# A change to a kernel

A Trainium2 kernel in raw Bass. Each change is traced through the code before it is run; then its result is given, and at the end why.

## The inputs

From the reference program:

~~~python
kernel_name = 'mk_metaformer_d1_conv_nhwc256_r2_9c6d52'
~~~

The reference program's inputs, by name, type and shape:

~~~text
x: float32 [1, 256, 64, 128]
L0_conv_protein_pair: float32 [1, 256, 256, 64]
L0_conv_compound_pair: float32 [1, 64, 64, 64]
L0_conv_z_mask: float32 [1, 256, 64, 1]
L0_conv_ln_w: float32 [128]
L0_conv_ln_b: float32 [128]
L0_conv_lnc_w: float32 [64]
L0_conv_lnc_b: float32 [64]
L0_conv_gate_w: float32 [128, 64]
L0_conv_gate_b: float32 [64]
L0_conv_lin_w: float32 [128, 64]
L0_conv_lin_b: float32 [64]
L0_conv_eg_w: float32 [128, 128]
L0_conv_eg_b: float32 [128]
L0_conv_as_w: float32 [64, 128]
L0_conv_as_b: float32 [128]
L0_ffn_Wr: float32 [128, 8]
L0_ffn_br: float32 [8]
L0_ffn_ln_g: float32 [8, 128]
L0_ffn_ln_b: float32 [8, 128]
L0_ffn_W1: float32 [8, 128, 512]
L0_ffn_b1: float32 [8, 512]
L0_ffn_W2: float32 [8, 512, 128]
L0_ffn_b2: float32 [8, 128]
~~~

## The kernel

This version passes the check below. Parts that the changes do not touch are left out, as marked.

~~~python
import numpy as np
import concourse.bass as bass
from concourse import mybir
from contextlib import ExitStack
f32 = mybir.dt.float32
bf16 = mybir.dt.bfloat16
ALU = mybir.AluOpType
ACT = mybir.ActivationFunctionType
AX = mybir.AxisListType
P = 128
NP, NC, E, C = 256, 64, 128, 64
IC = NP // P
TG = 4
GROUPS = IC * NC // TG
GH = GROUPS // IC
XB = 4
# ... lines 17 to 33 stand in the diff
BATCHES = ((0, 0, NC), (1, 0, SPLIT), (1, SPLIT, NC))
AHEAD = 7
BIG = 3.0e38
f16 = mybir.dt.float16
i32 = mybir.dt.int32
u32 = mybir.dt.uint32
def pipeline(eng, count, unroll, stages, depth=2, before=None, after=None):
    longest = max(max(lag) if isinstance(lag, tuple) else lag for lag, _ in stages)
    peel = -(-(longest + depth) // unroll)
    def step(n, u, top):
        for lag, stage in stages:
            if isinstance(lag, tuple):
                at_work = [not isinstance(n, int) or 0 <= n - l < top for l in lag]
                if any(at_work):
                    stage(n, u, at_work)
                continue
            if isinstance(n, int) and not 0 <= n - lag < top:
                continue
            stage(n - lag, (u - lag) % unroll)
    for n in range(peel * unroll):
        if before and n % unroll == 0:
            before(n)
        step(n, n % unroll, count)
    if after:
        assert after[0] >= count - 1
    with eng.Fori(peel, count // unroll) as t:
        if before:
            before(t * unroll)
        for u in range(unroll):
            step(t * unroll + u, u, count)
    if after and after[0] == count - 1:
        after[1]()
    for n in range(count, count + longest):
        if before and n % unroll == 0:
            before(n)
        step(n, n % unroll, count)
        if after and after[0] == n:
            after[1]()
def wait_reuse(eng, sem, n, depth, base=0):
    if isinstance(n, int) and n < depth:
        if base:
# ... lines 75 to 82 stand in the diff
        def sem(name):
            return ctx.enter_context(nc.semaphore(name))
        PPb = sb("PPb", [P, P, IC * C])
        AB = sb("AB", [P, IC, C, NC])
# ... lines 87 to 90 left out
        rows = sb("rows", [P, NC, ROW])
        xr = rows[:, :, :].rearrange("p j r -> p (j r)")[:, 0:XS * TG * E].rearrange("p (s t e) -> p s t e", s=XS, t=TG)
        work = sb("work", [P, 5632])
# ... lines 94 to 120 left out
        ident = Wr_ident[:, NE:]
# ... lines 122 to 131 left out
        xk = ABTf[:, 0:2048].rearrange("p (s t e) -> p s t e", s=4, t=TG)
# ... lines 133 to 168 stand in the diff
        W1s = flat[:, 8192:12288].rearrange("p (e h) -> p e h", e=NE)
        W2s = flat[:, 12288:16384].rearrange("p (e k d) -> p e k d", e=NE, k=HC)
        b1r = CPz[0:1, :, :].rearrange("p c j -> p (c j)")
        ABf = AB[:, :, :, :].rearrange("p h c j -> p (h c j)")
# ... lines 173 to 196 stand in the diff
            "w_loaded u_loaded v_setup p_setup t_setup cp_loaded cp_done "
# ... lines 198 to 200 left out
            "x1T_psum x1T_copied x1_kept logit_psum logit_done "
# ... lines 202 to 208 stand in the diff
        g_loaded = [sem(f"g_loaded{u}") for u in range(4)]
        pp_loaded = [sem(f"pp_loaded{u}") for u in range(IC)]
# ... lines 211 to 219 stand in the diff
        block = ctx.enter_context(nc.Block())
        x3 = x.rearrange("o (p h) j e -> (o h) p j e", p=P)
        g4 = g_dram.rearrange("p (n q) -> p n q", n=GROUPS)
        NW, NV = 8, 9
        out_rows = out.rearrange("o i j e -> (o i j) e")
        @block.sync
        def _(sp):
# ... lines 227 to 231 left out
            def load_x(n, u):
                wait_reuse(sp, s.x_normP, n, XS)
                wait_reuse(sp, s.x_normA, n, XS)
                sp.dma_start(xr[:, u, :, :].rearrange("p t e -> p (t e)"),
                             xg[bass.ds(n // GH, 1), :, bass.ds(n % GH, 1), :].rearrange("h p n q -> p (h n q)")).then_inc(x_loaded[u], 16)
# ... lines 237 to 239 left out
                if u % 4 == 0:
                    for q in range(2):
                        sp.dma_start(CPraw[q * C:(q + 1) * C, bass.ds(n * 2, 8), :],
# ... lines 243 to 249 stand in the diff
                        sp.wait_ge(g_stored[v], 16 * (GROUPS // 4))
                else:
                    sp.wait_ge(s.tail_done, 1)
                sp.wait_ge(s.blk_done, 8 * (h + 1))
                def load_gates(n, u):
                    wait_reuse(sp, s.x1_kept, n, 4, GH * h)
                    wait_reuse(sp, s.x1T_psum, n, 4, GH * h)
                    sp.dma_start(gr[:, u, :, :].rearrange("p t e -> p (t e)"),
                                 g4[:, bass.ds(n + GH * h, 1), :].rearrange("p a q -> p (a q)")).then_inc(g_loaded[u], 16)
                    sp.dma_start(xk[:, u, :, :].rearrange("p t e -> p (t e)"),
                                 xg[h:h + 1, :, bass.ds(n, 1), :].rearrange("h p n q -> p (h n q)")).then_inc(g_loaded[u], 16)
# ... lines 261 to 264 left out
            sp.dma_start(W1s, W1.rearrange("e d h -> d e h")).then_inc(fw_loaded, 16)
            sp.dma_start(W2s, W2.rearrange("e (k p) d -> p e k d", p=P)).then_inc(fw_loaded, 16)
            sp.dma_start(b1r, b1.rearrange("(o e) d -> o (e d)", o=1)).then_inc(fw_loaded, 16)
# ... lines 268 to 282 stand in the diff
            sp.wait_ge(s.tbl_done, 1)
# ... lines 284 to 304 stand in the diff
            pool.memset(allone[:, :], 1.0).then_inc(s.p_setup, 1)
            pool.memset(meanw[:, :], 1.0 / P).then_inc(s.p_setup, 1)
            pool.memset(run[:, :], 0.0).then_inc(s.p_setup, 1)
            pool.wait_ge(s.p_setup, 10)
            pool.affine_select(out=ident[:, :], in_=ident[:, :], compare_op=ALU.not_equal, fill=1.0,
                               base=0, pattern=[[-1, P]], channel_multiplier=1).then_inc(s.p_setup, 1)
            pool.tensor_copy(K8[:, :], K8i).then_inc(s.p_setup, 1)
            pool.tensor_copy(IG[:, :], IGi[:, :]).then_inc(s.p_setup, 1)
            pool.tensor_copy(tau[:, :], taui[:, :]).then_inc(s.p_setup, 1)
            pool.affine_select(out=tri[:, :], in_=tri[:, :], compare_op=ALU.is_ge, fill=0.0,
                               base=-1, pattern=[[1, P]], channel_multiplier=-1).then_inc(s.p_setup, 1)
# ... lines 316 to 336 left out
            for h in range(IC):
# ... lines 338 to 355 left out
                def scatter(j0, j1):
                    for j in range(j0, j1):
                        pool.indirect_dma_start(row_dram, bass.IndirectOffsetOnAxis(ap=idx[:, j:j + 1], axis=0),
                                                rows[:, j, :], None).then_inc(scattered, 16)
                if h == 0:
                    pipeline(pool, GH, 2, [((0, X1LAG), power)])
                    pool.wait_ge(s.tail, 12)
                    set_keep(0)
                else:
                    for g in range(AHEAD):
                        move_rows(g)
# ... lines 367 to 372 stand in the diff
                            move_rows(AHEAD + i // 2)
                        if i == GH:
                            pool.wait_ge(s.tail_done, 2)
                        if i >= GH:
# ... lines 377 to 410 stand in the diff
            row = lambda a: a.rearrange("(o n) -> o n", o=1)
            with nc.allow_non_contiguous_dma(reason="vectors of weights"):
# ... lines 413 to 430 left out
            def norm_x(n, u):
# ... lines 432 to 435 left out
                for t in (2, 3):
                    c = u % XB * TG + t
                    i = act.activation(zh[:, u % 2, t, :], xr[:, u, t, :], ACT.Identity, bias=xsh[:, v, c:c + 1],
                                       scale=xrs[:, v, c:c + 1])
# ... lines 440 to 465 left out
            for h in range(IC):
# ... lines 467 to 501 left out
                def weights(b):
                    _, j0, j1 = BATCHES[b]
# ... lines 504 to 511 left out
                if h:
# ... lines 513 to 518 left out
                    act.activation(gbT, ps[7][:, 0:2 * NE], ACT.Copy).then_inc(s.gb_kept, 1)
                    act.wait_ge(s.gb_kept, 1)
                    for e in range(NE):
                        a = act.activation(Am[:, e, :], ident[:, :], ACT.Identity, bias=gbT[:, NE + e:NE + e + 1], scale=gbT[:, e:e + 1])
                    a.then_inc(s.am_done, 1)
                weights(2 * h)
# ... lines 525 to 547 stand in the diff
            def stat_x(b):
# ... lines 549 to 618 left out
            for n in range(GROUPS + 2):
# ... lines 620 to 624 left out
                    dve.memset(CPz[:, :, :], 0.0).then_inc(s.v_setup, 1)
# ... lines 626 to 632 stand in the diff
            def choose(b):
                h, j0, j1 = BATCHES[b]
                nj, c = j1 - j0, choices[b]
                tails = [TAIL * b]
                def tail(i):
                    i.then_inc(s.tail, 1)
                    tails[0] += 1
                    dve.wait_ge(s.tail, tails[0])
                over = lambda a, shape: a.rearrange("p (t o) -> p t o", o=1).broadcast_to(shape)
# ... lines 642 to 649 left out
                for r in range(2):
# ... lines 651 to 654 left out
                    if r == 0:
                        tail(dve.tensor_tensor(c.oh, k8, bc(c.m12[:, S1, :]), ALU.is_equal))
                        tail(dve.scalar_tensor_tensor(L[:, j0:j1, :], c.oh, -BIG, L[:, j0:j1, :], ALU.mult, ALU.add))
                dve.tensor_tensor(c.m12[:, DL, :], c.m12[:, M2, :], c.m12[:, M1, :], ALU.subtract)
# ... lines 659 to 673 stand in the diff
                tail(dve.tensor_copy(tot[:, :], c.rank[:, :, nj - 1:nj].rearrange("p g o -> p (g o)")))
                dve.tensor_scalar(c.base, IG[:, :], float(CAP), -1.0, ALU.mult, ALU.add)
                sh, dv = (rows[:, j0:j1, q:q + 1].rearrange("p j o -> p (j o)") for q in (SH, RS))
                tail(dve.tensor_tensor(sh, sh, dv, ALU.mult))
                dve.tensor_tensor(c.base, c.base, run[:, :], ALU.add)
# ... lines 679 to 695 stand in the diff
            for h in range(IC):
# ... lines 697 to 734 left out
                def deviations(i, u, at_work):
# ... lines 736 to 739 left out
                    if at_work[1]:
                        at = bass.ds((i - X1LAG - 1) * TG, TG)
# ... lines 742 to 756 left out
                def gate_b(n, u4):
# ... lines 758 to 762 left out
                    dve.tensor_tensor(gr[:, u4, :, :], gr[:, u4, :, :], xk[:, u4, :, :], ALU.add).then_inc(s.x1_done, 1)
# ... lines 764 to 767 left out
            def step(i):
# ... lines 769 to 801 stand in the diff
                fs[0] += 1
# ... lines 803 to 812 left out
            for r in range(3):
                fstep(dve.tensor_copy(b2p[:, r, :], b2s))
                if r < 2:
# ... lines 816 to 847 stand in the diff
            pe.wait_ge(s.v_setup, 2)
# ... lines 849 to 871 left out
                i.then_inc(s.proj_done, 1)
# ... lines 873 to 881 stand in the diff
                        pe.wait_ge(s.blk_done, 8 * h)
# ... lines 883 to 944 left out
                    pe.wait_ge(s.gb_kept, 1)
# ... lines 946 to 952 stand in the diff
            for e in range(NE):
# ... lines 954 to 956 left out
                pe.matmul(ps[e % 4][:, :], mean16, b1r[:, e * H:(e + 1) * H], start=False, stop=True).then_inc(s.ft_setup, 1)
# ... lines 958 to 1011 stand in the diff
    nc = bacc.Bacc("TRN2", target_bir_lowering=False, num_devices=1)
    arrays, args = {}, []
    for name in INS:
# ... lines 1015 to 1026 stand in the diff
    + ["L0_ffn_" + n for n in "Wr br ln_g ln_b W1 b1 W2 b2".split()]
~~~

## The check

Each version is built for the chip and then run in the instruction-level simulator with its race detector on. The run must end, and the outputs must be finite and agree with the reference within bounds. A version can fail by a data race, a semaphore race, a deadlock, NaN or inf, wrong values, a read of memory that it has not written, or a refusal by the build. The simulator fills memory that was never written with NaN and refuses most reads of bytes that still belong to an earlier tile.

## Change 1, to the kernel above

~~~diff
--- before.py
+++ after.py
@@ -17,17 +17,21 @@
 XS = 16
 NE, D, H = 8, 128, 512
 HC = H // P
-NPAIR = NE * (NE - 1) // 2
+NL = NE - 1
+NG = 2 * NL
 N = NP * NC
 RB = 2
 TR = RB * P
 CAP = N + TR
 CT = CAP // TR
-RING = 4
-TILES = -(-((N + NPAIR * (TR - 1)) // TR) // RING) * RING
+RING = 10
+TP = -(-((N + NL * (TR - 1)) // TR) // RING) * RING
+ROWS = NL * CAP + TR
 SCALE = 16.0
 ROW = D + 8
-R1, RS, SH, WLO, WHI, TOK = range(D, D + 6)
+R1, RS, SH, WLO, WHI, TOK, POS = range(D, D + 7)
+XN = ROW
+ROW2 = ROW + D
 X1LAG = 4
 STEPS = GH + X1LAG
 SPLIT = 28
@@ -75,8 +79,28 @@
             eng.wait_ge(sem, base)
         return
     eng.wait_ge(sem, n + (base - depth + 1))
+def two_lists(eng, stages, before=None):
+    longest = max(lag for lag, _ in stages)
+    assert longest + 2 <= RING and TP % RING == 0
+    def fixed(t0, t1):
+        for t in range(t0, t1):
+            if before and t % RING == 0:
+                before(t)
+            for lag, stage in stages:
+                n = t - lag
+                if 0 <= n < 2 * TP:
+                    stage(n, n % RING, n // RING, n // TP)
+    fixed(0, RING)
+    for p in range(2):
+        with eng.Fori(p * TP // RING + 1, (p + 1) * TP // RING) as i:
+            if before:
+                before(i * RING)
+            for v in range(RING):
+                for lag, stage in stages:
+                    stage(i * RING + (v - lag), (v - lag) % RING, i + (v - lag) // RING, p)
+        fixed((p + 1) * TP, (p + 1) * TP + (longest if p else RING))
 def build(nc, x, pp, cp, z_mask, ln_w, ln_b, lnc_w, lnc_b, gate_w, gate_b, lin_w, lin_b, eg_w, eg_b,
-          as_w, as_b, Wr, br, ffn_g, ffn_b, W1, b1, W2, b2, pairs, out, g_dram, row_dram):
+          as_w, as_b, Wr, br, ffn_g, ffn_b, W1, b1, W2, b2, out, g_dram, row_dram, row2_dram):
     with ExitStack() as ctx:
         def sb(name, shape, dt=f32):
             return ctx.enter_context(nc.sbuf_tensor(name, shape, dt))
@@ -133,36 +157,35 @@
         L = work[:, 3072:3584].rearrange("p (j e) -> p j e", e=NE)
         M1, M2, S1, S2, DL, LT, PA, PB, PT, PID = range(10)
         idx = sb("idx", [P, NC], u32)
-        tot = sb("tot", [P, NPAIR], bf16)
-        run = sb("run", [P, NPAIR])
-        IG = sb("IG", [P, NPAIR])
-        IGi = work[:, 5568:5568 + NPAIR].bitcast(i32)
-        pairT = sb("pairT", [P, 2, NPAIR])
+        tot = sb("tot", [P, NG], bf16)
+        run = sb("run", [P, NG])
+        IG = sb("IG", [P, NG])
+        IGi = work[:, 5568:5568 + NG].bitcast(i32)
         tri = sb("tri", [P, P], bf16)
         allone = sb("allone", [P, P], bf16)
         meanw = sb("meanw", [P, P])
-        pad = work[:, 1536:1536 + RB * ROW].rearrange("p (b r) -> p b r", b=RB)
         tokid = sb("tokid", [P, IC, NC], i32)
         tau = sb("tau", [P, 1])
         taui = work[:, 5608:5609].bitcast(i32)
-        nti = work[:, 0:2 * NPAIR].bitcast(i32).rearrange("p (v g) -> p v g", v=2)
-        ntf = work[:, 64:64 + 8 * NPAIR].rearrange("p (v g) -> p v g", v=8)
+        nti = work[:, 0:2 * NG].bitcast(i32).rearrange("p (v g) -> p v g", v=2)
+        ntf = work[:, 64:64 + 8 * NG].rearrange("p (v g) -> p v g", v=8)
         Q = work[:, 320:328]
         gbM = sb("gbM", [2 * NE, 2 * NE])
-        TAIL, FSTEPS = 27, 16
-        first_row = work[0:1, 512:512 + P].bitcast(i32)
-        experts = work[0:1, 768:768 + 2 * P + 4].bitcast(i32).rearrange("p (n v) -> p n v", v=2)
+        TAIL, FSTEPS = 25, 16
+        EL = 4
+        first_row = work[0:1, 512:512 + 2 * TP].bitcast(i32)
+        experts = work[0:1, 768:768 + EL + 2 * TP + RING].bitcast(i32)
         class Choice:
             def __init__(self, space, nj, eqs, oh, rank, ohp, keep, m12, base):
                 def take(start, size):
                     return space[:, start:start + size]
                 self.eqs = take(eqs, NE * nj).rearrange("p (j e) -> p j e", e=NE)
                 self.oh = take(oh, NE * nj).rearrange("p (j e) -> p j e", e=NE)
-                self.rank = take(rank, NPAIR * nj).rearrange("p (g j) -> p g j", g=NPAIR)
-                self.ohp = take(ohp, NPAIR * nj // 2).bitcast(bf16).rearrange("p (g j) -> p g j", g=NPAIR)
-                self.keep = take(keep, NPAIR * nj // 2).bitcast(bf16).rearrange("p (g j) -> p g j", g=NPAIR)
+                self.rank = take(rank, NG * nj).rearrange("p (g j) -> p g j", g=NG)
+                self.ohp = take(ohp, NG * nj // 2).bitcast(bf16).rearrange("p (g j) -> p g j", g=NG)
+                self.keep = take(keep, NG * nj // 2).bitcast(bf16).rearrange("p (g j) -> p g j", g=NG)
                 self.m12 = take(m12, 10 * nj).rearrange("p (v j) -> p v j", v=10)
-                self.base = take(base, NPAIR)
+                self.base = take(base, NG)
         flat = PPb[:, :, :].rearrange("p a b -> p (a b)")
         W1h = flat[:, 0:4096].bitcast(f16).rearrange("p (e r h) -> p e r h", e=NE, r=2)
         W2h = flat[:, 4096:8192].bitcast(f16).rearrange("p (e r k d) -> p e r k d", e=NE, r=2, k=HC)
@@ -173,24 +196,25 @@
         b2s = ABf[0:1, 0:NE * D]
         b2p = ABf[0:1, 1024:2560].bitcast(bf16).rearrange("p (r n) -> p r n", r=3)
         b2K = ABf[:, 2560:3072].bitcast(bf16)
-        nk = NPAIR * SPLIT // 2
+        nk = NG * SPLIT // 2
         at = 4480 + 2 * NE * SPLIT
         choices = [Choice(work, NC, 0, 512, 1024, 2816, 3712, 4608, 5376),
                    Choice(ABf, SPLIT, 4480, 4480 + NE * SPLIT, at, at + 2 * nk, at + 3 * nk, at + 4 * nk, at + 4 * nk + 10 * SPLIT),
                    Choice(work, NC - SPLIT, 0, 512, 1024, 2816, 3712, 4608, 5376)]
-        at += 4 * nk + 10 * SPLIT + NPAIR
-        choices[2].keep = ABf[:, at:at + NPAIR * (NC - SPLIT) // 2].bitcast(bf16).rearrange("p (g j) -> p g j", g=NPAIR)
+        at += 4 * nk + 10 * SPLIT + NG
+        choices[2].keep = ABf[:, at:at + NG * (NC - SPLIT) // 2].bitcast(bf16).rearrange("p (g j) -> p g j", g=NG)
+        at += NG * (NC - SPLIT) // 2
+        pad = ABf[:, at:at + RB * ROW2].rearrange("p (b r) -> p b r", b=RB)
+        assert at + RB * ROW2 <= IC * C * NC
         gbn = ABf[0:2 * NE, 3072:3200]
         gbT = ABf[:, 3200:3216]
         Am = ABf[:, 3328:4352].rearrange("p (e m) -> p e m", e=NE)
         Hf = ABf[:, 0:2 * RB * H].rearrange("p (e q h) -> p e q h", e=2, q=2)
-        Hp = ABf[:, 4096:8192].bitcast(f16).rearrange("p (s r k t) -> p s r k t", s=4, r=2, k=HC)
+        Hp = rows[:, :, :].rearrange("p j r -> p (j r)")[:, 0:RING // 2 * 2 * H].bitcast(f16).rearrange(
+            "p (s r k t) -> p s r k t", s=RING // 2, r=2, k=HC)
         Bf = B[:, :, :].rearrange("p j c -> p (j c)")
-        Rw = Bf[:, 0:RING * RB * ROW].rearrange("p (s b r) -> p s b r", s=RING, b=RB)
-        xn = Bf[:, 1088:2112].rearrange("p (s b d) -> p s b d", s=RING, b=RB)
-        xTp = Bf[:, 2112:2624].bitcast(f16).rearrange("p (s r t) -> p s r t", s=2, r=2)
-        acc = Bf[:, 2624:3648].rearrange("p (s b d) -> p s b d", s=RING, b=RB)
-        token = Bf[:, 3648:3648 + RING * RB].bitcast(u32).rearrange("p (s b) -> p s b", s=RING)
+        xTp = Bf[:, 0:RING // 2 * TR].bitcast(f16).rearrange("p (s r t) -> p s r t", s=RING // 2, r=2)
+        Rw = flat[:, 8192:8192 + RING * RB * ROW2].rearrange("p (s b r) -> p s b r", s=RING, b=RB)
         mean16 = ABf[0:1, 4352:4480]
         ps = [ctx.enter_context(nc.psum_tensor(f"ps{i}", [P, 512], f32)) for i in range(8)]
         S = {n: sem(n) for n in (
@@ -202,7 +226,7 @@
             "rs_kept tail w_given rank_psum keep_set tail_done "
             "table Q_done tbl_psum cnt_done tbl_done pads_out pad_set "
             "gbM_step f_step ft_setup gb_kept am_done w1_high w2_high b3f_dma "
-            "norm_next token_next store_next token_kept xn_done xT_psum xT_hi xT_lo y_first y_done".split())}
+            "store_next xn_done xT_psum xT_hi xT_lo y_psum y_done".split())}
         s = type("S", (), S)
         x_loaded = [sem(f"x_loaded{u}") for u in range(XS)]
         g_stored = [sem(f"g_stored{u}") for u in range(4)]
@@ -211,9 +235,7 @@
         moved = [sem(f"moved{u}") for u in range(4)]
         scattered = sem("scattered")
         fw_loaded = sem("fw_loaded")
-        h_psum, h_done = ([sem(f"{name}{q}") for q in range(4)] for name in ("h_psum", "h_done"))
-        h_parts = [sem(f"h_parts{q}") for q in range(4)]
-        y_psum = [sem(f"y_psum{e}") for e in range(2)]
+        h_psum, h_done, h_parts = ([sem(f"{name}{q}") for q in range(2)] for name in ("h_psum", "h_done", "h_parts"))
         r_loaded = [sem(f"r_loaded{u}") for u in range(RING)]
         o_stored = [sem(f"o_stored{u}") for u in range(RING)]
         HB = (2, 3, 6, 7)
@@ -243,7 +265,6 @@
                                      cpv[:, bass.ds(n * 2, 8), :]).then_inc(s.cp_loaded, 16)
             for n in range(GROUPS):
                 load_x(n, n % XS)
-            sp.dma_start(pairT[:, :, :], pairs.rearrange("(o r) g -> o r g", o=1).broadcast_to([P, 2, NPAIR])).then_inc(s.cp_loaded, 16)
             for h in range(IC):
                 if h == 0:
                     for v in range(4):
@@ -268,15 +289,17 @@
             sp.dma_start(gbn[0:NE, :], ffn_g).then_inc(fw_loaded, 16)
             sp.dma_start(gbn[NE:, :], ffn_b).then_inc(fw_loaded, 16)
             sp.dma_start(b2s, b2.rearrange("(o e) d -> o (e d)", o=1)).then_inc(fw_loaded, 16)
-            sp.wait_ge(s.pad_set, 3)
-            sp.dma_start(row_dram[NPAIR * CAP:NPAIR * CAP + TR, :].rearrange("(p b) r -> p b r", b=RB), pad).then_inc(s.pads_out, 16)
+            sp.wait_ge(s.pad_set, 2)
+            lists = ((row_dram, ROW), (row2_dram, ROW2))
+            for rows_of, width in lists:
+                sp.dma_start(rows_of[NL * CAP:ROWS, :].rearrange("(p b) r -> p b r", b=RB), pad[:, :, 0:width]).then_inc(s.pads_out, 16)
             sp.wait_ge(s.cnt_done, 1)
-            with sp.Fori(0, NPAIR // 4) as quad:
-                _, counts = nc.values_load_multi_w_load_instructions(nti[0:1, 1, bass.ds(quad * 4, 4)], [mybir.EngineType.SP],
+            for v, (rows_of, width) in enumerate(lists):
+                _, counts = nc.values_load_multi_w_load_instructions(nti[0:1, 1, v * NL:(v + 1) * NL], [mybir.EngineType.SP],
                                                                      min_val=0, max_val=N)
-                for k in range(4):
-                    sp.dma_start(row_dram[bass.ds((quad * 4 + k) * CAP + counts[k], TR), :].rearrange("(p b) r -> p b r", b=RB),
-                                 pad).then_inc(s.pads_out, 16)
+                for g in range(NL):
+                    sp.dma_start(rows_of[bass.ds(counts[g] + g * CAP, TR), :].rearrange("(p b) r -> p b r", b=RB),
+                                 pad[:, :, 0:width]).then_inc(s.pads_out, 16)
             sp.wait_ge(s.f_step, FSTEPS)
             for r in range(3):
                 sp.dma_start(b2K[r:r + 1, :], b2p[:, r, :]).then_inc(s.b3f_dma, 16)
@@ -284,21 +307,23 @@
             for u in range(4):
                 sp.wait_ge(moved[u], 16 * NC // 4)
             sp.wait_ge(scattered, 16 * NC)
-            sp.wait_ge(s.pads_out, 16 * (NPAIR + 1))
-            def load_tile(n, u):
-                if not isinstance(n, int) or n >= RING:
-                    sp.wait_ge(s.y_done, n - (RING - 1))
-                    sp.wait_ge(s.token_kept, n - (RING - 1))
-                first = sp.value_load(first_row[:, bass.ds(n, 1)], min_val=0, max_val=NPAIR * CT)
-                sp.dma_start(Rw[:, u, :, :].rearrange("p b r -> p (b r)"),
-                             row_dram[bass.ds(first * TR, TR), :].rearrange("(p b) r -> p (b r)", b=RB)).then_inc(r_loaded[u], 16)
-            pipeline(sp, TILES, RING, [(0, load_tile)], depth=RING)
+            sp.wait_ge(s.pads_out, 16 * (NG + 2))
+            def load_tile(n, u, c, p):
+                if isinstance(n, int) and n == TP:
+                    for v in range(RING):
+                        sp.wait_ge(o_stored[v], 16 * RB * (TP // RING))
+                elif not isinstance(n, int) or n >= RING:
+                    sp.wait_ge(o_stored[u], c * (16 * RB))
+                first = sp.value_load(first_row[:, bass.ds(n, 1)], min_val=0, max_val=NL * CT)
+                rows_of, width = lists[p]
+                sp.dma_start(Rw[:, u, :, 0:width], rows_of[bass.ds(first * TR, TR), :].rearrange("(p b) r -> p b r", b=RB)).then_inc(r_loaded[u], 16)
+            two_lists(sp, [(0, load_tile)])
         @block.gpsimd
         def _(pool):
             pool.memset(half[:, :], -0.5).then_inc(s.p_setup, 1)
             pool.memset(ident[:, :], 0.0).then_inc(s.p_setup, 1)
             pool.iota(K8i[:, :], pattern=[[-1, NE]], base=NE, channel_multiplier=0).then_inc(s.p_setup, 1)
-            pool.iota(IGi[:, :], pattern=[[1, NPAIR]], base=0, channel_multiplier=0).then_inc(s.p_setup, 1)
+            pool.iota(IGi[:, :].rearrange("p (l g) -> p l g", l=2), pattern=[[0, 2], [1, NL]], base=0, channel_multiplier=0).then_inc(s.p_setup, 1)
             pool.iota(taui[:, :], pattern=[[0, 1]], base=0, channel_multiplier=1).then_inc(s.p_setup, 1)
             pool.iota(tokid[:, :, :], pattern=[[NC, IC], [1, NC]], base=0, channel_multiplier=IC * NC).then_inc(s.p_setup, 1)
             pool.memset(tri[:, :], 1.0).then_inc(s.p_setup, 1)
@@ -367,6 +392,9 @@
                     pool.wait_ge(s.blk_done, 16)
                     set_keep(1)
                     set_keep(2)
+                    pool.memset(pad[:, :, :], 0.0).then_inc(s.pad_set, 1)
+                    pool.wait_ge(s.pad_set, 1)
+                    pool.memset(pad[:, :, TOK:POS + 1].bitcast(i32), 1 << 20).then_inc(s.pad_set, 1)
                     for i in range(STEPS):
                         power(i, i % 2, [i < GH, i >= X1LAG])
                         if i % 2 == 0 and AHEAD + i // 2 < GH:
@@ -377,34 +405,22 @@
                             scatter(TG * (i - GH), TG * (i - GH + 1))
                     scatter(TG * X1LAG, SPLIT)
                     pool.wait_ge(s.tail_done, 3)
-                    pool.memset(pad[:, :, 0:TOK], 0.0).then_inc(s.pad_set, 1)
-                    pool.memset(pad[:, :, TOK + 1:], 0.0).then_inc(s.pad_set, 1)
-                    pool.memset(pad[:, :, TOK:TOK + 1].bitcast(i32), 1 << 20).then_inc(s.pad_set, 1)
                     scatter(SPLIT, NC)
             last_token = pool.to_reg(N - 1)
-            def norm_tile(n, u):
-                pool.wait_ge(r_loaded[u], (n // RING) * 16 + 16)
-                wait_reuse(pool, s.xT_psum, n, RING)
-                pool.sem_inc(s.norm_next, 1)
-                for b in range(RB):
-                    i = pool.tensor_scalar(xn[:, u, b, :], Rw[:, u, b, 0:D], Rw[:, u, b, RS:RS + 1], Rw[:, u, b, SH:SH + 1], ALU.mult, ALU.add)
-                i.then_inc(s.xn_done, 1)
-            def keep_token(n, u):
-                pool.wait_ge(r_loaded[u], (n // RING) * 16 + 16)
-                if not isinstance(n, int) or n >= RING:
-                    pool.wait_ge(o_stored[u], (n // RING) * 16 * RB)
-                pool.sem_inc(s.token_next, 1)
-                pool.tensor_copy(token[:, u, :], Rw[:, u, :, TOK:TOK + 1].rearrange("p b o -> p (b o)").bitcast(u32)).then_inc(s.token_kept, 1)
-            def store_tile(n, u):
-                pool.wait_ge(s.token_kept, n + 1)
+            last_row = pool.to_reg(ROWS - 1)
+            def store_tile(n, u, c, p):
                 pool.wait_ge(s.y_done, n + 1)
                 pool.sem_inc(s.store_next, 1)
                 for b in range(RB):
-                    pool.indirect_dma_start(out_rows, bass.IndirectOffsetOnAxis(ap=token[:, u, b:b + 1], axis=0),
-                                            acc[:, u, b, :], None, bounds_check=last_token, oob_is_err=False).then_inc(o_stored[u], 16)
-            pipeline(pool, TILES, RING, [(0, norm_tile), (2, keep_token), (3, store_tile)], depth=RING)
+                    if p == 0:
+                        pool.indirect_dma_start(row2_dram, bass.IndirectOffsetOnAxis(ap=Rw[:, u, b, POS:POS + 1].bitcast(u32), axis=0),
+                                                Rw[:, u, b, :], None, bounds_check=last_row, oob_is_err=False).then_inc(o_stored[u], 16)
+                    else:
+                        pool.indirect_dma_start(out_rows, bass.IndirectOffsetOnAxis(ap=Rw[:, u, b, TOK:TOK + 1].bitcast(u32), axis=0),
+                                                Rw[:, u, b, 0:D], None, bounds_check=last_token, oob_is_err=False).then_inc(o_stored[u], 16)
+            two_lists(pool, [(0, store_tile)])
             for u in range(RING):
-                pool.wait_ge(o_stored[u], 16 * RB * (TILES // RING))
+                pool.wait_ge(o_stored[u], 16 * RB * (2 * TP // RING))
         @block.scalar
         def _(act):
             col = lambda a: a.rearrange("(p o) -> p o", o=1)
@@ -525,23 +541,21 @@
             for e in range(NE):
                 act.wait_ge(s.ft_setup, e + 2)
                 act.activation(W1h[:, e, 0, :], ps[e % 4][:, :], ACT.Copy).then_inc(s.w1_high, 1)
-            def xT_high(n, u):
+            def xT_high(n, u, c, p):
                 act.wait_ge(s.xT_psum, n + 1)
-                if not isinstance(n, int) or n >= 2:
-                    act.wait_ge(h_psum[3], n - 1)
-                act.activation(xTp[:, u % 2, 0, :], ps[u % 2][:, 0:TR], ACT.Copy).then_inc(s.xT_hi, 1)
-            def gelus(n, u, e):
-                high = Hp[:, (2 * u + e) % 4, 0, :, :].rearrange("p k t -> p (k t)")
-                if not isinstance(n, int) or n >= 2:
-                    act.wait_ge(y_psum[e], n - 1)
+                act.activation(xTp[:, u % 5, 0, :], ps[u % 2][:, 0:TR], ACT.Copy).then_inc(s.xT_hi, 1)
+            def gelus(n, u, c, p):
+                high = Hp[:, u % 5, 0, :, :].rearrange("p k t -> p (k t)")
+                if not isinstance(n, int) or n >= 5:
+                    act.wait_ge(s.y_psum, n - 4)
                 for q in range(2):
-                    act.wait_ge(h_psum[2 * e + q], n + 1)
-                    if not isinstance(n, int) or n >= 1:
-                        act.wait_ge(h_parts[2 * e + q], n)
-                    full = ps[HB[2 * e + q]][:, :]
-                    act.activation(Hf[:, e, q, :], full, ACT.Gelu, scale=1.0 / SCALE)
-                    act.activation(high[:, q * H:(q + 1) * H], full, ACT.Gelu, scale=1.0 / SCALE).then_inc(h_done[2 * e + q], 1)
-            pipeline(act, TILES, RING, [(0, xT_high), (1, lambda n, u: gelus(n, u, 0)), (1, lambda n, u: gelus(n, u, 1))])
+                    act.wait_ge(h_psum[q], n + 1)
+                    if not isinstance(n, int) or n >= 2:
+                        act.wait_ge(h_parts[q], n - 1)
+                    full = ps[HB[2 * (u % 2) + q]][:, :]
+                    act.activation(Hf[:, u % 2, q, :], full, ACT.Gelu, scale=1.0 / SCALE)
+                    act.activation(high[:, q * H:(q + 1) * H], full, ACT.Gelu, scale=1.0 / SCALE).then_inc(h_done[q], 1)
+            two_lists(act, [(0, xT_high), (2, gelus)])
         @block.vector
         def _(dve):
             dve.memset(asz[:, :, :], 0.0).then_inc(s.v_setup, 1)
@@ -626,7 +640,7 @@
                 if n >= 2:
                     ab_x(n - 2)
             dve.wait_ge(s.v_setup, 6)
-            dve.wait_ge(s.cp_loaded, 16 * (2 * GROUPS // 4 + 1))
+            dve.wait_ge(s.cp_loaded, 16 * (2 * GROUPS // 4))
             for q in range(2):
                 lo, hi = q * C, (q + 1) * C
                 dve.tensor_copy(CPz[lo:hi, q::2, :], CPraw[lo:hi, :, q::2].rearrange("k j c -> k c j")).then_inc(s.cp_done, 1)
@@ -659,15 +673,15 @@
                 dve.tensor_tensor(c.m12[:, PA, :], c.m12[:, S1, :], c.m12[:, S2, :], ALU.max)
                 dve.tensor_tensor(c.m12[:, PB, :], c.m12[:, S1, :], c.m12[:, S2, :], ALU.min)
                 tail(dve.tensor_tensor(c.m12[:, LT, :], c.m12[:, S1, :], c.m12[:, S2, :], ALU.is_gt))
-                dve.tensor_scalar(c.m12[:, PT, :], c.m12[:, PA, :], -0.5, 1.5, ALU.mult, ALU.add)
+                dve.tensor_scalar(c.m12[:, PT, :], c.m12[:, PA, :], -1.0, float(NE), ALU.mult, ALU.add)
+                dve.tensor_scalar(c.m12[:, PID, :], c.m12[:, PB, :], -1.0, float(NE - 1), ALU.mult, ALU.add)
                 tail(dve.tensor_scalar(c.m12[:, LT, :], c.m12[:, LT, :], -2.0, 1.0, ALU.mult, ALU.add))
-                dve.tensor_tensor(c.m12[:, PT, :], c.m12[:, PT, :], c.m12[:, PA, :], ALU.mult)
                 tail(dve.tensor_tensor(c.m12[:, DL, :], c.m12[:, DL, :], c.m12[:, LT, :], ALU.mult))
-                tail(dve.tensor_tensor(c.m12[:, PID, :], c.m12[:, PT, :], c.m12[:, PB, :], ALU.subtract))
-                tail(dve.tensor_scalar(c.m12[:, PID, :], c.m12[:, PID, :], float(NPAIR - 1), None, ALU.add))
-                gj = [P, NPAIR, nj]
-                tail(dve.tensor_tensor(c.ohp, c.m12[:, PID, :].rearrange("p (o j) -> p o j", o=1).broadcast_to(gj),
-                                       over(IG[:, :], gj), ALU.is_equal))
+                gj, lj = [P, NG, nj], [P, NL, nj]
+                for v, group in ((0, PT), (1, PID)):
+                    i = dve.tensor_tensor(c.ohp[:, v * NL:(v + 1) * NL, :], c.m12[:, group, :].rearrange("p (o j) -> p o j", o=1).broadcast_to(lj),
+                                          over(IG[:, v * NL:(v + 1) * NL], lj), ALU.is_equal)
+                tail(i)
                 dve.wait_ge(s.keep_set, 2 * b + 2)
                 fl = lambda a: a.rearrange("p g j -> p (g j)")
                 tail(dve.tensor_tensor_scan(fl(c.rank), fl(c.keep), fl(c.ohp), 0.0, ALU.mult, ALU.add))
@@ -679,17 +693,21 @@
                 tail(dve.tensor_scalar(sh, sh, -1.0, 1.0, ALU.mult, ALU.add))
                 dve.wait_ge(s.rank_psum, b + 1)
                 if h == 0:
-                    dve.memset(rows[:, :, TOK + 1:], 0.0)
+                    dve.memset(rows[:, :, POS + 1:], 0.0)
                 dve.tensor_copy(rows[:, j0:j1, TOK:TOK + 1].rearrange("p j o -> p (j o)").bitcast(i32), tokid[:, h, j0:j1])
-                dve.tensor_tensor(run[:, :], run[:, :], ps[7][:, 64:64 + NPAIR], ALU.add)
-                tail(dve.tensor_tensor(c.base, c.base, ps[7][:, 0:NPAIR], ALU.add))
+                dve.tensor_tensor(run[:, :], run[:, :], ps[7][:, 64:64 + NG], ALU.add)
+                tail(dve.tensor_tensor(c.base, c.base, ps[7][:, 0:NG], ALU.add))
+                if b == len(BATCHES) - 1:
+                    dve.tensor_copy(nti[:, 1, :], run[:, :]).then_inc(s.cnt_done, 1)
                 tail(dve.tensor_tensor(c.rank, c.rank, over(c.base, gj), ALU.add))
                 tail(dve.tensor_tensor(c.rank, c.rank, c.ohp, ALU.mult))
-                tail(dve.tensor_reduce(c.m12[:, PT, :], c.rank.rearrange("p g j -> p j g"), AX.X, ALU.add))
+                dve.tensor_reduce(c.m12[:, PT, :], c.rank[:, 0:NL, :].rearrange("p g j -> p j g"), AX.X, ALU.add)
+                tail(dve.tensor_reduce(c.m12[:, PID, :], c.rank[:, NL:, :].rearrange("p g j -> p j g"), AX.X, ALU.add))
                 if h:
                     for u in range(4):
                         dve.wait_ge(moved[u], 16 * NC // 4)
-                tail(dve.tensor_copy(idx[:, j0:j1], c.m12[:, PT, :]))
+                dve.tensor_copy(idx[:, j0:j1], c.m12[:, PT, :])
+                tail(dve.tensor_copy(rows[:, j0:j1, POS:POS + 1].rearrange("p j o -> p (j o)").bitcast(u32), c.m12[:, PID, :]))
                 assert tails[0] == TAIL * (b + 1), tails
                 dve.wait_ge(s.w_given, b + 1)
                 dve.tensor_scalar(rows[:, j0:j1, WLO:WHI + 1], rows[:, j0:j1, WLO:WHI + 1], 1.0 / SCALE, None, ALU.mult).then_inc(s.tail_done, 1)
@@ -769,33 +787,31 @@
                 i.then_inc(s.table, 1)
                 steps[0] += 1
                 dve.wait_ge(s.table, steps[0])
-            NT_, ENDS, ONES, CMP, TMP, OHG, T2 = range(7)
-            dve.tensor_copy(nti[:, 1, :], run[:, :]).then_inc(s.cnt_done, 1)
-            dve.memset(ntf[:, ONES, :], 1.0)
+            NT_, ENDS, KEEP, CMP, TMP = range(5)
+            by_list = lambda a: a.rearrange("p (l g) -> p l g", l=2)
+            dve.memset(ntf[:, KEEP, :], 1.0)
             step(dve.tensor_scalar(ntf[:, NT_, :], run[:, :], float(TR - 1), None, ALU.add))
+            dve.memset(ntf[:, KEEP, NL:NL + 1], 0.0)
             step(dve.tensor_copy(nti[:, 0, :], ntf[:, NT_, :]))
             step(dve.tensor_scalar(nti[:, 0, :], nti[:, 0, :], TR.bit_length() - 1, None, ALU.arith_shift_right))
             step(dve.tensor_copy(ntf[:, NT_, :], nti[:, 0, :]))
-            step(dve.tensor_tensor_scan(ntf[:, ENDS, :], ntf[:, ONES, :], ntf[:, NT_, :], 0.0, ALU.mult, ALU.add))
-            q = lambda k: Q[:, k:k + 1]
+            step(dve.tensor_tensor_scan(ntf[:, ENDS, :], ntf[:, KEEP, :], ntf[:, NT_, :], 0.0, ALU.mult, ALU.add))
             step(dve.tensor_scalar(ntf[:, CMP, :], ntf[:, ENDS, :], tau[:, :], None, ALU.is_le))
             step(dve.tensor_tensor(ntf[:, TMP, :], ntf[:, CMP, :], ntf[:, ENDS, :], ALU.mult))
-            dve.tensor_reduce(q(3), ntf[:, CMP, :], AX.X, ALU.add)
-            step(dve.tensor_reduce(q(4), ntf[:, TMP, :], AX.X, ALU.max))
-            dve.tensor_scalar(ntf[:, OHG, :], IG[:, :], q(3), None, ALU.is_equal)
-            step(dve.tensor_scalar(q(0), q(3), float(CT), None, ALU.mult))
-            dve.tensor_tensor(ntf[:, TMP, :], ntf[:, OHG, :], pairT[:, 0, :], ALU.mult)
-            dve.tensor_tensor(ntf[:, T2, :], ntf[:, OHG, :], pairT[:, 1, :], ALU.mult)
-            step(dve.tensor_tensor(q(0), q(0), tau[:, :], ALU.add))
-            dve.tensor_reduce(q(1), ntf[:, TMP, :], AX.X, ALU.add)
-            dve.tensor_reduce(q(2), ntf[:, T2, :], AX.X, ALU.add)
-            step(dve.tensor_tensor(q(0), q(0), q(4), ALU.subtract))
-            step(dve.tensor_scalar(q(0), q(0), float(NPAIR * CT), None, ALU.min))
+            dve.tensor_reduce(Q[:, 4:6], by_list(ntf[:, CMP, :]), AX.X, ALU.add)
+            step(dve.tensor_reduce(Q[:, 6:8], by_list(ntf[:, TMP, :]), AX.X, ALU.max))
+            step(dve.tensor_scalar(Q[:, 0:2], Q[:, 4:6], float(CT), tau[:, :], ALU.mult, ALU.add))
+            for v in range(2):
+                dve.tensor_scalar(Q[:, 2 + v:3 + v], Q[:, 4 + v:5 + v], float(v), float(NE - 1), ALU.add, ALU.min)
+            step(dve.tensor_tensor(Q[:, 0:2], Q[:, 0:2], Q[:, 6:8], ALU.subtract))
+            step(dve.tensor_scalar(Q[:, 0:2], Q[:, 0:2], float(NL * CT), None, ALU.min))
             dve.sem_inc(s.Q_done, 1)
+            dve.memset(experts, 0)
             dve.wait_ge(s.tbl_psum, 1)
-            dve.memset(experts[:, 0:2, :], 0)
-            dve.tensor_copy(first_row, ps[6][0:1, 0:P])
-            dve.tensor_copy(experts[:, 2:, :], ps[6][0:1, P:3 * P].rearrange("p (v n) -> p n v", v=2)).then_inc(s.tbl_done, 1)
+            for table, at in ((first_row, 0), (experts[:, EL:EL + 2 * TP], 2 * P)):
+                i = dve.tensor_copy(table.rearrange("p (l n) -> p l n", l=2),
+                                    ps[6][0:1, at:at + 2 * P].rearrange("p (l n) -> p l n", l=2)[:, :, 0:TP])
+            i.then_inc(s.tbl_done, 1)
             fs = [0]
             def fstep(i):
                 i.then_inc(s.f_step, 1)
@@ -816,32 +832,34 @@
                     fstep(dve.tensor_tensor(b2s, b2s, b2p[:, r, :], ALU.subtract))
             fstep(dve.memset(b2K, 0.0))
             assert fs[0] == FSTEPS, fs
-            def xT_low(n, u):
+            def norm(n, u, c, p):
+                if p == 0:
+                    dve.wait_ge(r_loaded[u], c * 16 + 16)
+                    for b in range(RB):
+                        i = dve.tensor_scalar(Rw[:, u, b, XN:], Rw[:, u, b, 0:D], Rw[:, u, b, RS:RS + 1], Rw[:, u, b, SH:SH + 1],
+                                              ALU.mult, ALU.add)
+                    i.then_inc(s.xn_done, 1)
+            def xT_low(n, u, c, p):
                 dve.wait_ge(s.xT_hi, n + 1)
-                dve.tensor_tensor(xTp[:, u % 2, 1, :], ps[u % 2][:, 0:TR], xTp[:, u % 2, 0, :], ALU.subtract).then_inc(s.xT_lo, 1)
-            def low(n, u, e):
-                high, rest = (Hp[:, (2 * u + e) % 4, r, :, :].rearrange("p k t -> p (k t)") for r in range(2))
-                if not isinstance(n, int) or n >= 2:
-                    dve.wait_ge(y_psum[e], n - 1)
+                dve.tensor_tensor(xTp[:, u % 5, 1, :], ps[u % 2][:, 0:TR], xTp[:, u % 5, 0, :], ALU.subtract).then_inc(s.xT_lo, 1)
+            def low(n, u, c, p):
+                high, rest = (Hp[:, u % 5, r, :, :].rearrange("p k t -> p (k t)") for r in range(2))
+                if not isinstance(n, int) or n >= 5:
+                    dve.wait_ge(s.y_psum, n - 4)
                 for q in range(2):
                     part = slice(q * H, (q + 1) * H)
-                    dve.wait_ge(h_done[2 * e + q], n + 1)
-                    dve.tensor_tensor(rest[:, part], Hf[:, e, q, :], high[:, part], ALU.subtract).then_inc(h_parts[2 * e + q], 1)
-            def mix(n, u, e):
-                dve.wait_ge(y_psum[e], n + 1)
-                if e == 0:
-                    if not isinstance(n, int) or n >= RING:
-                        dve.wait_ge(o_stored[u], (n // RING) * 16 * RB)
-                else:
-                    dve.wait_ge(s.y_first, n + 1)
+                    dve.wait_ge(h_done[q], n + 1)
+                    dve.tensor_tensor(rest[:, part], Hf[:, u % 2, q, :], high[:, part], ALU.subtract).then_inc(h_parts[q], 1)
+            def mix(n, u, c, p):
+                dve.wait_ge(s.y_psum, n + 1)
+                if p:
+                    dve.wait_ge(r_loaded[u], c * 16 + 16)
+                share = WHI if p else WLO
                 for b in range(RB):
-                    i = dve.scalar_tensor_tensor(acc[:, u, b, :], ps[4 + e][:, b * D:(b + 1) * D], Rw[:, u, b, WLO + e:WLO + e + 1],
-                                                 Rw[:, u, b, 0:D] if e == 0 else acc[:, u, b, :], ALU.mult, ALU.add)
-                i.then_inc(s.y_done if e else s.y_first, 1)
-            def part(f, e):
-                return lambda n, u: f(n, u, e)
-            pipeline(dve, TILES, RING, [(0, xT_low), (1, part(low, 0)), (2, part(mix, 0)),
-                                     (1, part(low, 1)), (2, part(mix, 1))], depth=4)
+                    i = dve.scalar_tensor_tensor(Rw[:, u, b, 0:D], ps[4 + u % 2][:, b * D:(b + 1) * D], Rw[:, u, b, share:share + 1],
+                                                 Rw[:, u, b, 0:D], ALU.mult, ALU.add)
+                i.then_inc(s.y_done, 1)
+            two_lists(dve, [(0, norm), (1, xT_low), (3, low), (5, mix)])
         @block.tensor
         def _(pe):
             pe.wait_ge(s.p_setup, 15)
@@ -873,9 +891,9 @@
             pipeline(pe, GROUPS, 4, [(0, zT_x), (1, proj)])
             pe.wait_ge(s.ab_done, GROUPS)
             def ranks(b):
-                pe.wait_ge(s.tail, TAIL * b + 20)
-                pe.matmul(ps[7][:, 0:NPAIR], tri[:, :], tot[:, :], start=True, stop=True)
-                pe.matmul(ps[7][:, 64:64 + NPAIR], allone[:, :], tot[:, :], start=True, stop=True).then_inc(s.rank_psum, 1)
+                pe.wait_ge(s.tail, TAIL * b + 18)
+                pe.matmul(ps[7][:, 0:NG], tri[:, :], tot[:, :], start=True, stop=True)
+                pe.matmul(ps[7][:, 64:64 + NG], allone[:, :], tot[:, :], start=True, stop=True).then_inc(s.rank_psum, 1)
             for h in range(IC):
                 for m in range(C // 2 // 4):
                     if h:
@@ -946,7 +964,7 @@
                 if h:
                     ranks(2)
             pe.wait_ge(s.Q_done, 1)
-            for k in range(3):
+            for k in range(4):
                 i = pe.matmul(ps[6][0:1, k * P:(k + 1) * P], Q[:, k:k + 1], ident[:, :], start=True, stop=True)
             i.then_inc(s.tbl_psum, 1)
             pe.wait_ge(s.am_done, 1)
@@ -958,54 +976,53 @@
             pe.wait_ge(s.f_step, FSTEPS)
             pe.wait_ge(s.b3f_dma, 48)
             pe.wait_ge(s.tbl_done, 1)
-            def xT(n, u):
-                pe.wait_ge(s.xn_done, n + 1)
+            def xT(n, u, c, p):
+                if p:
+                    pe.wait_ge(r_loaded[u], c * 16 + 16)
+                else:
+                    pe.wait_ge(s.xn_done, n + 1)
                 wait_reuse(pe, s.xT_lo, n, 2)
                 for b in range(RB):
-                    i = pe.transpose(ps[u % 2][:, b * P:(b + 1) * P], xn[:, u, b, :], ident[:, :])
+                    i = pe.transpose(ps[u % 2][:, b * P:(b + 1) * P], Rw[:, u, b, XN:], ident[:, :])
                 i.then_inc(s.xT_psum, 1)
             chosen = []
-            def load_experts(n):
+            def load_experts(t):
                 _, chosen[:] = nc.values_load_multi_w_load_instructions(
-                    experts[:, bass.ds(n, RING + 2), :].rearrange("p n v -> p (n v)"), [mybir.EngineType.PE],
-                    min_val=0, max_val=NE - 1,
-                    skip_runtime_bounds_check_because="each is an expert of the pairs' table, or the zero before them")
-            def up(n, u, e):
-                x_ = chosen[((u + 1) % RING + 1) * 2 + e]
+                    experts[:, bass.ds(t, RING + EL)], [mybir.EngineType.PE], min_val=0, max_val=NE - 1,
+                    skip_runtime_bounds_check_because="each is an expert of a list's table, or the zero before and behind them")
+            def up(n, u, c, p):
+                x_ = chosen[(u + 2) % RING + EL - 2]
                 pe.wait_ge(s.xT_lo, n + 1)
                 w = lambda r, k: W1h[:, bass.ds(x_, 1), r, k * P:(k + 1) * P].rearrange("p a m -> p (a m)")
                 for k in range(HC):
-                    q = 2 * e + k // 2
-                    if k % 2 == 0 and (not isinstance(n, int) or n >= 1):
-                        pe.wait_ge(h_done[q], n)
-                    o = ps[HB[q]][:, k % 2 * TR:(k % 2 + 1) * TR]
-                    pe.matmul(o, w(0, k), xTp[:, u % 2, 0, :], start=True, stop=False)
-                    pe.matmul(o, w(0, k), xTp[:, u % 2, 1, :], start=False, stop=False)
-                    i = pe.matmul(o, w(1, k), xTp[:, u % 2, 0, :], start=False, stop=True)
+                    q = k // 2
+                    if k % 2 == 0 and (not isinstance(n, int) or n >= 2):
+                        pe.wait_ge(h_done[q], n - 1)
+                    o = ps[HB[2 * (u % 2) + q]][:, k % 2 * TR:(k % 2 + 1) * TR]
+                    pe.matmul(o, w(0, k), xTp[:, u % 5, 0, :], start=True, stop=False)
+                    pe.matmul(o, w(0, k), xTp[:, u % 5, 1, :], start=False, stop=False)
+                    i = pe.matmul(o, w(1, k), xTp[:, u % 5, 0, :], start=False, stop=True)
                     if k % 2:
                         i.then_inc(h_psum[q], 1)
-            def down(n, u, e):
-                hs = (2 * u + e) % 4
-                x_ = chosen[(u + 2) % RING * 2 + e]
-                if not isinstance(n, int) or n >= 1:
-                    pe.wait_ge(s.y_first if e == 0 else s.y_done, n)
-                o = lambda b: ps[4 + e][:, b * D:(b + 1) * D]
+            def down(n, u, c, p):
+                x_ = chosen[(u + 4) % RING + EL - 4]
+                if not isinstance(n, int) or n >= 2:
+                    pe.wait_ge(s.y_done, n - 1)
+                o = lambda b: ps[4 + u % 2][:, b * D:(b + 1) * D]
                 w = lambda r, k: W2h[:, bass.ds(x_, 1), r, k, :].rearrange("p a d -> p (a d)")
-                hk = lambda r, k, b: Hp[:, hs, r, k, b * P:(b + 1) * P]
-                pe.matmul(ps[4 + e][:, 0:RB * D], allone[:, :],
+                hk = lambda r, k, b: Hp[:, u % 5, r, k, b * P:(b + 1) * P]
+                pe.matmul(ps[4 + u % 2][:, 0:RB * D], allone[:, :],
                           b2K[:, bass.ds(x_ * D, D)].rearrange("p (b d) -> p b d", b=1).broadcast_to([P, RB, D]), start=True, stop=False)
                 for k in range(HC):
                     if k % 2 == 0:
-                        pe.wait_ge(h_parts[2 * e + k // 2], n + 1)
+                        pe.wait_ge(h_parts[k // 2], n + 1)
                     for b in range(RB):
                         pe.matmul(o(b), hk(0, k, b), w(0, k), start=False, stop=False)
                         pe.matmul(o(b), hk(1, k, b), w(0, k), start=False, stop=False)
                     for b in range(RB):
                         i = pe.matmul(o(b), hk(0, k, b), w(1, k), start=False, stop=(k == HC - 1 and b == RB - 1))
-                i.then_inc(y_psum[e], 1)
-            def part(f, e):
-                return lambda n, u: f(n, u, e)
-            pipeline(pe, TILES, RING, [(0, xT), (1, part(up, 0)), (2, part(down, 0)), (1, part(up, 1)), (2, part(down, 1))], before=load_experts)
+                i.then_inc(s.y_psum, 1)
+            two_lists(pe, [(0, xT), (2, up), (4, down)], before=load_experts)
 def kernel(**inputs):
     import concourse.bacc as bacc
     from concourse.bass_utils import run_bass_kernel_spmd as run
@@ -1015,12 +1032,11 @@
         a = np.ascontiguousarray(inputs[name])
         arrays["in_" + name] = a
         args.append(nc.dram_tensor("in_" + name, a.shape, f32, kind="ExternalInput").ap())
-    arrays["pairs"] = np.array([(a, b) for a in range(NE) for b in range(a + 1, NE)], np.float32).T.copy()
-    args.append(nc.dram_tensor("pairs", (2, NPAIR), f32, kind="ExternalInput").ap())
     out = nc.dram_tensor("out", (1, NP, NC, E), f32, kind="ExternalOutput").ap()
     g_dram = nc.dram_tensor("g_dram", (P, IC * NC * E), f32, kind="Internal").ap()
-    row_dram = nc.dram_tensor("row_dram", (NPAIR * CAP + TR, ROW), f32, kind="Internal").ap()
-    build(nc, *args, out, g_dram, row_dram)
+    row_dram = nc.dram_tensor("row_dram", (ROWS, ROW), f32, kind="Internal").ap()
+    row2_dram = nc.dram_tensor("row2_dram", (ROWS, ROW2), f32, kind="Internal").ap()
+    build(nc, *args, out, g_dram, row_dram, row2_dram)
     r = run(nc, [arrays], core_ids=[0])
     return r.results[0]["out"]
 INS = ["x"] + ["L0_conv_" + n for n in "protein_pair compound_pair z_mask ln_w ln_b lnc_w lnc_b gate_w gate_b lin_w lin_b eg_w eg_b as_w as_b".split()] \
~~~

### Trace

1. Hunks in order.
   - Constants: seven-group lists; RING 10, TP, ROWS, POS, XN, ROW2.
   - New `two_lists` schedule; `build` loses `pairs` and gains `row2_dram`.
   - Tables of width NG; `pad` moves to ABf; TAIL 27→25.
   - `Hp` moves to `rows`, `xTp` to Bf[0:1280], `Rw` to flat from 8192.
   - Semaphores: per-expert ones merge. `pairT` DMA goes.
   - SP: pads for two lists, new `load_tile`.
   - Pool: iota, pad memsets, `store_tile` only.
   - ACT: `xT_high` lag 0, `gelus` lag 2.
   - DVE: `choose`, tile tables, `norm`/`xT_low`/`low`/`mix` at lags 0, 1, 3, 5.
   - PE: NG ranks, four table matmuls, `xT`/`up`/`down` at lags 0, 2, 4.
   - Host: `row2_dram`.

2. Constants. N=16384, TR=256, CAP=16640, CT=65, NL=7, NG=14. (16384+7*255)/256 rounds up to 71, then to TP=80. ROWS=7*16640+256=116736. ROW=136, ROW2=264, POS=134. The last pad starts at most at 16384+6*16640=116224 and ends at 116480, inside ROWS. The filler tile 455 starts at row 116480 and ends at 116736, also inside.

3. Do the moved buffers fit? `at`: 4480+448=4928, plus 784+280+14 gives 6006, plus 252 gives 6258; pad takes 528, ending at 6786 of 8192. `Hp` takes 5120 of the 8704 floats of `rows`. `Rw` takes 10*2*264=5280, ending at 13472 of 16384 in `flat`. `xTp` takes 1280 floats. All fit.

4. Is pad written after the AB data are dead? Pool waits `blk_done` 16, which is both halves of eight, then memsets, waits `pad_set` 1, and memsets TOK and POS with 1<<20. SP waits for 2. That is closed.

5. Do the tail counts agree? The LT, LT, DL, ohp, scan and tot steps now land at 13 to 18, and PE waits `TAIL * b + 18`. After tot come sh, sh, base, rank, rank, reduce and POS: 25, the asserted value. DL still lands at 15, so an unprinted wait for it in `weights` keeps its meaning.

6. Group numbers: S is 8-e, so PT = 8-PA is the lower expert and PID = 7-PB is the higher expert minus one, both 0 to 6. IG counts 0..6 twice. The tile table adds v to the group for list 1, capped at 7, giving the right expert. KEEP is 0 at column 7, so the scan restarts per list. Four 128-column matmuls fill exactly the 512 fp32 of ps[6]. Values hold.

7. `nti[:, 1, :]` is now written inside `choose(2)` at work[14:28], under that batch's `eqs`. The printed later lines never read `eqs`, and `run` was completed by the waited `tail` before it. No fault is visible.

8. Pads: two filler DMAs plus 14 make 16, matching `16 * (NG + 2)`. The removed `pairT` load matches the lowered `cp_loaded` wait of 16*16.

9. Could the first `Rw` load overwrite raw weights W1s/W2s? SP first waits `f_step` 16. The conversion lines are left out in part, so nothing is concluded against it. `Hp` over `rows`: the first load waits `scattered` 16*64 and all `moved`, and `gelus` follows from that load.

10. Ring reuse in steady state, tile n=30 (u=0, c=3). SP waits `o_stored[0]` >= 96, which is three tiles of two 16-increments. The Trainium skill's DMA page requires the full count before data count as landed, and this is the full count. `xT` reuses ps[0] after `xT_lo` >= 29, tile 28. `up` reuses its banks after `h_done` >= 29. `down` waits `y_done` >= 29. `gelus` waits `y_psum` >= 26, tile 25, for `Hp` slot 0. `xTp` slot 0 was read by up(25); ACT passed gelus(27), hence up(27), before xT_high(30). All are ordered.

11. Does the ordinary pipeline advance? PE step t needs norm(t), xT_low(t-2), low(t-4), mix(t-6), all reached by DVE before or in step t. DVE step t-1 needs ACT step t-2 and PE step t-2 at most. SP load t needs store t-10, whose mix ran at DVE step t-5. It runs inside a list.

12. What happens at the boundary between lists? After the p=0 loop (i = 1..7, t = 10..79), `fixed(80, 90)` runs, keeping the stages interleaved: `n = t - lag; if 0 <= n < 2 * TP`. Nothing drains list 0 before tile 80 enters. At t=80 PE's order is xT(80), up(78), down(76); then xT(81), up(79), down(77), and down(79) only at t=83.

13. What does xT(80) need? p=1, u=0, c=8, so `pe.wait_ge(r_loaded[u], c * 16 + 16)` is 144, the ninth load on slot 0, tile 80. Eight earlier loads give only 128. SP's load_tile at `n == TP` waits, for every v, for `o_stored[v]` >= 16*2*8 = 256. Slot 9 reaches 256 only with tiles 9, 19, ..., 79 all stored, so tile 79 must be stored before tile 80 is loaded.

14. Can tile 79 be stored first? Pool's store_tile(79) waits `y_done` >= 80, incremented by DVE's mix(79), which waits `y_psum` >= 80 from PE's down(79). On PE, down(79) stands behind xT(80) in program order, and matmuls and waits on that queue are issued in order; the Trainium skill's TensorE page lets only LDWEIGHTS be pulled ahead, and MATMULs stay in program order. Even up(78) and up(79) stand behind the wait. So PE waits for load 80, SP waits for store 79, Pool waits for mix 79, DVE waits for down 79, which is behind PE's wait.

15. Could p be 0 or the wait be skipped there? `fixed` passes `n // TP` = 1 and the plain integer 80, so both branches are taken. Could another increment raise `r_loaded[0]` or `o_stored`? Only SP's load and Pool's two scatters per tile touch them. DVE shows the same cycle by itself: xT_low(80) at t=81 precedes mix(79) at t=84. Filler tiles do not change counts, since each tile still increments through its stores.

16. Weighing: buffers, counts, tables and reuse close on the printed lines, with the `f_step` coverage partly unprinted. The list boundary gives a circular wait independent of data and timing, reached after list 0 is mostly processed and before any output row is written. The forecast is a hang.

Verdict before the run: it deadlocks (chance of passing: 3 in 100).

### Result

The version failed with a data race.

~~~text
RaceCondition: Single-core race (core 0)
WRITE(work) without proper synchronization with prior op WRITE(work) which is DVE instruction #1320, but this WRITE is only synchronized with DVE instructions through #1319.
Prior Instruction I-6762 : DVE Memset out=[dt.int32@work_set+768:[[5632, 1], [1, 154]]] mode=Const constant=0 
Current Instruction I-6765 : DVE TensorCopy out=[dt.int32@work_set+772:[[5632, 1], [1, 140]]] in=[dt.float32@ps6_set+256:[[512, 1], [128, 2], [1, 70]]]  update:S[tbl_done]++1
~~~

## Trying a fix

The message names two unordered DVE writes. Memset #1320 fills `experts`, 154 words at work+768; the later TensorCopy writes 140 of them from work+772, `EL` words in. The 140 are 2 * 70: `TP` rounds to 70, not the trace's 80. `dve.wait_ge(s.tbl_psum, 1)` proves only what preceded `Q_done`. The old memset covered just the two leading entries, disjoint from the copy; `dve.memset(experts, 0)` set this off. The memset needs a completion wait, which `step` supplies, keeping both zero ends.

Steps 12 to 15 also found a circular wait that the race hid. With `TP` 70, `load_tile(70)` needs tile 69 stored, while PE's `xT(70)` stands before `down(69)`. Each list must drain before the next starts, because list 1 reads rows that list 0 stores.

~~~diff
--- before.py
+++ after.py
@@ -83,5 +83,5 @@
     longest = max(lag for lag, _ in stages)
     assert longest + 2 <= RING and TP % RING == 0
-    def fixed(t0, t1):
+    def fixed(t0, t1, p):
         for t in range(t0, t1):
             if before and t % RING == 0:
@@ -89,8 +89,8 @@
             for lag, stage in stages:
                 n = t - lag
-                if 0 <= n < 2 * TP:
-                    stage(n, n % RING, n // RING, n // TP)
-    fixed(0, RING)
+                if p * TP <= n < (p + 1) * TP:
+                    stage(n, n % RING, n // RING, p)
     for p in range(2):
+        fixed(p * TP, p * TP + RING, p)
         with eng.Fori(p * TP // RING + 1, (p + 1) * TP // RING) as i:
             if before:
@@ -99,5 +99,5 @@
                 for lag, stage in stages:
                     stage(i * RING + (v - lag), (v - lag) % RING, i + (v - lag) // RING, p)
-        fixed((p + 1) * TP, (p + 1) * TP + (longest if p else RING))
+        fixed((p + 1) * TP, (p + 1) * TP + longest, p)
 def build(nc, x, pp, cp, z_mask, ln_w, ln_b, lnc_w, lnc_b, gate_w, gate_b, lin_w, lin_b, eg_w, eg_b,
           as_w, as_b, Wr, br, ffn_g, ffn_b, W1, b1, W2, b2, out, g_dram, row_dram, row2_dram):
@@ -807,5 +807,5 @@
             step(dve.tensor_scalar(Q[:, 0:2], Q[:, 0:2], float(NL * CT), None, ALU.min))
             dve.sem_inc(s.Q_done, 1)
-            dve.memset(experts, 0)
+            step(dve.memset(experts, 0))
             dve.wait_ge(s.tbl_psum, 1)
             for table, at in ((first_row, 0), (experts[:, EL:EL + 2 * TP], 2 * P)):
~~~

The wait on `table` orders the memset before the copy. Each list now runs its last `longest` steps before tile 70 enters, so `down(69)`, `mix(69)` and store 69 can finish before load 70 is needed. Tile numbers, slots, parities and counts stay as they were; PE reloads `chosen` at 70 with the same offsets. The remaining risks are one more register load on PE, and a race or wrong value in the expert phase, which no run has reached. Chance of passing: 80 in 100.

The patched version passed the check.

The run confirms that the race is gone and that both lists run to the end with right outputs; the patched version was not run on a chip. The patch cures the fault. The two parts of the patch, the `step` around the memset and the drain, were not tested apart: no run showed the hang, and the need for the drain rests on the code. The last stages of list 0 no longer interleave with the first of list 1; the two-list layout stays whole.

## Why change 1 failed

Two writes by DVE to the same bytes need a completion increment at or after the first, waited for before the second, or an explicit drain between them. The rule comes from the message. Before the change the clear and the copy wrote disjoint bytes, so they needed no order between them.

The second rule comes from the code: where a load waits for the last store of a list, no engine may place a wait for that load in front of the work which the store needs.

The Trainium skill's Vector engine page says the drain is no visibility fence, but it measured read-after-write. Whether this write-after-write, with the wait for PE's reply to the earlier `Q_done` and the copy into `first_row` between, would harm a chip is unclear and not run.

The trace in hindsight. Step 6 passed over the tables with "Values hold" and no step visited `dve.memset(experts, 0)`. Step 16 then counts the tables among the things that close, though no step checked what orders two DVE writes to the same bytes. Asking which increment at or after the memset the copy waits for would have shown none.

Step 2 also has `TP` wrong. The inner `//` floors 18169/256 to 70, so TP is 70, not 80. In steps 12 to 15, which carry the 80 on, the list-0 loop therefore runs i = 1 to 6, the boundary tile is 70, `xT` waits for 128 against 112 from seven loads, and the loader waits for 224, which needs tile 69 stored.

With those numbers the circular wait still follows from the code. It lies after the tables, so the race is met first; the hang itself was never run. The patched version removes it: each list ends with `fixed((p + 1) * TP, (p + 1) * TP + longest, p)`, which finishes its last tiles before the next list's first.

To carry over. When a clear is widened so that a later write on the same engine overlaps it, find a completion increment at or after the clear that the later write waits for, or an explicit drain between the two; a reply from another engine to a signal sent before the clear does not cover it.
